# A change to a kernel

A Trainium2 kernel in raw Bass. Each change is traced through the code before it is run; then its result is given, and at the end why.

## The inputs

From the reference program:

~~~python
kernel_name = 'mk_perceiver_d2_seqx_r2_4e9af7'
~~~

The reference program's inputs, by name, type and shape:

~~~text
x: float32 [2, 128, 512]
ctx_1024: float32 [2, 2048, 512]
mask_Bx1xSxS2_ff0: float32 [2, 1, 128, 2048]
L0_xattn_cos: float32 [2048, 32]
L0_xattn_sin: float32 [2048, 32]
L0_xattn_ln_lat_g: float32 [512]
L0_xattn_ln_lat_b: float32 [512]
L0_xattn_ln_ctx_g: float32 [512]
L0_xattn_ln_ctx_b: float32 [512]
L0_xattn_Wq: float32 [512, 1024]
L0_xattn_Wkv: float32 [512, 2048]
L0_xattn_Wo: float32 [1024, 512]
L0_xattn_bo: float32 [512]
L0_attn_wq: float32 [512, 512]
L0_attn_bq: float32 [512]
L0_attn_wk: float32 [512, 512]
L0_attn_bk: float32 [512]
L0_attn_wv: float32 [512, 512]
L0_attn_bv: float32 [512]
L0_attn_wp: float32 [512, 512]
L0_attn_bp: float32 [512]
L0_ffn_weight: float32 [512, 512]
L1_xattn_wo_w: float32 [512, 512]
L1_xattn_wo_b: float32 [512]
L1_attn_query_mat: float32 [512, 16, 64]
L1_attn_key_mat: float32 [512, 16, 64]
L1_attn_value_mat: float32 [512, 16, 64]
L1_attn_linear_m1: float32 [1024, 512]
L1_ffn_W1: float32 [8, 512, 2048]
L1_ffn_b1: float32 [8, 2048]
L1_ffn_W2: float32 [8, 2048, 512]
L1_ffn_b2: float32 [8, 512]
L1_ffn_Wr: float32 [512, 8]
L1_ffn_br: float32 [8]
~~~

## The kernel

This version passes the check below. Parts that the changes do not touch are left out, as marked.

~~~python
from contextlib import ExitStack
import concourse.bass as bass
from concourse import mybir
F32 = mybir.dt.float32
F32R = mybir.dt.float32r
ACT = mybir.ActivationFunctionType
ALU = mybir.AluOpType
AX = mybir.AxisListType
P = 128
NB = 2
D = 512
KD = D // P
# ... lines 13 to 20 left out
NQ = 4
# ... lines 22 to 38 left out
def program(nc, I, out):
    top = ExitStack()
    with top:
# ... lines 42 to 81 left out
        with nc.Block() as block:
            @block.sync
            def _(sp):
                for b in range(NB):
                    sp.dma_start(resid[:, b, :], I["x"][b]).then_inc(consts_in, 16)
                sp.dma_start(ident[:], I["ident"]).then_inc(consts_in, 16)
            @block.vector
            def _(dve):
                dve.memset(ones_row[:], 1.0).then_inc(ones_set, 1)
        cross_attention_rotary(nc, I, locals())
        behind_cross_attention(nc, I, locals())
        stored = sem("stored")
        with nc.Block() as block:
            @block.sync
            def _(sp):
                for b in range(NB):
                    sp.dma_start(out[b], resid[:, b, :]).then_inc(stored, 16)
                sp.wait_ge(stored, 16 * NB)
def behind_cross_attention(nc, I, env):
    sem = env["sem"]
    place = env["place"]
    env["x1_k"] = place("x1_k", [P, 2, S], 141)
    env["x1_mask"] = place("x1_mask", [P, NB, S], 157)
    env["x1_val"] = place("x1_val", [P, 2, NCH, P], 173)
    env["sa1_wq"], env["sa1_wk"] = (place(f"sa1_{n}", [P, KD, 1024], kb) for n, kb in (("wq", 0), ("wk", 16)))
    env["sa1_wv"], env["sa1_wp"] = place("sa1_wv", [P, KD, 1024], 141), place("sa1_wp", [P, 8, D], 157)
    env["sa1_wp_in"] = sem("sa1_wp_in")
    env["w1_raw"], env["w2_raw"] = place("w1_raw", [P, 2, KD, 512], 32), place("w2_raw", [P, 2, 4, D], 48)
    env["w1_in"], env["w2_in"] = ([sem(f"{n}_in{r}") for r in range(2)] for n in ("w1", "w2"))
    env["mo_b2"] = place("mo_b2", [E_MOE, D], 138.5)
    latents(nc, I, env)
def cross_attention_rotary(nc, I, env):
    sem, sb_in, ps_in = env["sem"], env["sb_in"], env["ps_in"]
    resid, ident, ones_row = env["resid"], env["ident"], env["ones_row"]
    normed, normed_T, norm_both = env["normed"], env["normed_T"], env["norm_both"]
    consts_in = env["consts_in"]
    ln_stats, ln_mv, ln_var, ln_std, ln_rstd = (env["ln_" + n] for n in ("stats", "mv", "var", "std", "rstd"))
    ln_s = env["ln_sem"]
    NC = NB * 4
    NT = NC * NQ
    QT = 2 * TOK
    with ExitStack() as st:
# ... lines 124 to 130 stand in the diff
        s = {n: sem("x0_" + n) for n in names}
        s_wq, s_wk = ([s[f"{n}_in{i}"] for i in range(2)] for n in ("wq", "wk"))
        place = env["place"]
        NWB = 7
        wv_raw = place("wv_raw", [P, NWB, 2, 512], 0)
        wv_lo, wv_hi = (place(n, [P, NWB, 2, 512], kb, F32R) for n, kb in (("wv_lo", 0), ("wv_hi", 28)))
        wk_raw = place("wk_raw", [P, 2, KD, 256], 56)
        wk_lo, wk_hi = (place(n, [P, 2, KD, 256], kb, F32R) for n, kb in (("wk_lo", 56), ("wk_hi", 64)))
        ctx_full = place("ctx_full", [P, KD, 512], 72)
        s_lo, s_hi = (place(n, [P, KD, 512], kb, F32R) for n, kb in (("s_lo", 72), ("s_hi", 80)))
        wo = place("x0_wo", [P, 8, D], 72)
        slabs = sb_in(st, "slabs", [P, 88 * 256 + (env["floor"] - env["base"]) // 4])
        ctx_hi = sb_in(st, "ctx_hi", [P, 2, KD, 512], F32R)
        ctx_lo = sb_in(st, "ctx_lo", [P, 2, KD, 512], F32R)
        ctx_raw = sb_in(st, "ctx_raw", [P, 4, D])
        tabs = sb_in(st, "tabs", [P, 2, 512])
        vals = sb_in(st, "vals", [P, 4, H * DH0])
        q_T = sb_in(st, "q_T", [P, NQ, 2, TOK])
        turned = sb_in(st, "turned", [P, 2, 2, 512])
        part = sb_in(st, "part", [P, 2, 512])
        prob = sb_in(st, "prob", [P, 2, 4, 512])
        attn_first = sb_in(st, "attn_T0", [P, 8, P])
        ones = sb_in(st, "ones_col", [P, DH0])
        vecs = sb_in(st, "vecs", [P, 4 * KD])
        lat_g, lat_b = vecs[:, 0:KD], vecs[:, KD:2 * KD]
        ctx_g, ctx_b = vecs[:, 2 * KD:3 * KD], vecs[:, 3 * KD:4 * KD]
        cst = sb_in(st, "cst", [P, 4, 6])
        cmv = sb_in(st, "cmv", [P, 2, 4, 2])
        cva = sb_in(st, "cva", [P, 4])
        csd = sb_in(st, "csd", [P, 4])
        crs = sb_in(st, "crs", [P, 2, 4])
        xst = sb_in(st, "xst", [P, NB, 6])
        xmv = sb_in(st, "xmv", [P, NB, 2])
        xva = sb_in(st, "xva", [P, NB])
        xsd = sb_in(st, "xsd", [P, NB])
        xrs = sb_in(st, "xrs", [P, NB])
        wq = vals[:].rearrange("p c n -> p (c n)").rearrange("p (g k n) -> p g k n", g=NQ, k=KD)
        summed = norm_both[:].rearrange("p a n -> p (a n)").rearrange("p (h t) -> p h t", h=H)
        attn = attn_first[:], ctx_raw[:, 0:2, :].rearrange("p a d -> p (a d)").rearrange("p (k t) -> p k t", k=8)
        den = q_T[:].rearrange("p g a t -> p (g a) t")[:, :, 0:P]
        bo = env["causal"]
        a_of = {"A11": (0, 0, 0), "A12": (0, 1, 0), "A22": (0, 1, 1),
                "S2": (1, 0, 0), "S4": (1, 1, 0), "S3": (1, 0, 1), "S1": (1, 1, 1)}
        w_of = {"B11": 0, "T1": 1, "T2": 2, "T3": 3, "T4": 4, "B21": 5, "B22": 6}
        NWD = 5
        full = {n: ctx_full[:, 2 * kh:2 * kh + 2, 256 * th:256 * th + 256]
                for n, kh, th in (("A11", 0, 0), ("A12", 1, 0), ("A21", 0, 1), ("A22", 1, 1))}
        k_ps = ps_in(st, "k_ps", [P, 2, 512])
        u_ps = ps_in(st, "u_ps", [P, 4, 512])
        o_ps = ps_in(st, "o_ps", [P, 2, 512])
        block = st.enter_context(nc.Block())
        @block.sync
        def _(sp):
            def load_ctx(n):
                if n >= 1:
                    sp.wait_ge(s["ctp"], 4 * n)
                sp.dma_start(ctx_raw[:], I["ctx_rows"][n * 512:(n + 1) * 512, :]
                             .rearrange("(c p) d -> p c d", p=P)).then_inc(s["ctx_in"], 16)
            def load_tab(n):
                if n >= 1:
                    sp.wait_ge(s["rope"], 24 * n)
                c = n % 4
                sp.dma_start(tabs[:], I["rot_tabs"][c * P:(c + 1) * P, :]
                             .rearrange("p (a n) -> p a n", a=2)).then_inc(s["tab_in"], 16)
            def load_wq(g):
                sp.dma_start(wq[:, g, :, :], I["wq_rows"][g * P:(g + 1) * P, :]
                             .rearrange("p (k n) -> p k n", k=KD)).then_inc(s_wq[g // 2], 16)
            def load_wv(i, to):
                sp.dma_start(wv_raw[:, to, :, :], I["wv_rows"][i * P:(i + 1) * P, :]
                             .rearrange("p (k n) -> p k n", k=2)).then_inc(s["wv_in"], 16)
            def load_wk(t):
# ... lines 202 to 209 stand in the diff
                load_wq(g)
            load_wk(0)
            load_wk(1)
            load_tab(0)
            for i, to in ((0, "B11"), (2, "T3"), (3, "B22"), (1, "B21")):
                load_wv(i, w_of[to])
            load_ctx(1)
# ... lines 217 to 228 stand in the diff
            sp.wait_ge(s["bo_added"], NB)
            sp.dma_start(env["causal"][:], I["causal4"]).then_inc(env["small_in"], 16)
            sp.wait_ge(s["v_mm"], 2 * NWB * NC)
            sp.dma_start(wo[:], rows4("wo0")).then_inc(s["wo_in"], 16)
            for n, w in env["sa0_w"].items():
                sp.dma_start(w[:], rows4("sa0_" + n)).then_inc(env["sa0_w_in"], 16)
            sp.wait_ge(s["k_mm"], 2 * NT)
            for n in ("sa0_bias", "sa0_bp", "sa0_bv", "sa0_rc", "sa0_rs"):
                sp.dma_start(env[n][:], I[n]).then_inc(env["sa0_w_in"], 16)
            sp.dma_start(env["sgn_w"][:], rows4("sgn_w")).then_inc(env["sa0_w_in"], 16)
        def stats(dve, n):
            dve.wait_ge(s["ctx_in"], 16 * (n + 1))
            for c in range(4):
                dve.bn_stats(cst[:, c, :], ctx_raw[:, c, :]).then_inc(s["c_step"], 1)
        def spread(dve, n):
            dve.wait_ge(s["c_step"], 13 * n + 4)
            for c in range(4):
                dve.bn_aggr(cmv[:, n % 2, c, :], cst[:, c, :]).then_inc(s["c_step"], 1)
            dve.wait_ge(s["c_step"], 13 * n + 8)
            dve.tensor_scalar(cva[:], cmv[:, n % 2, :, 1], EPS, None, ALU.add).then_inc(s["c_var"], 1)
        def center(dve, n):
            dve.wait_ge(s["c_std"], n + 1)
            dve.reciprocal(crs[:, n % 2, :], csd[:]).then_inc(s["c_step"], 1)
            dve.wait_ge(s["c_step"], 13 * n + 9)
            for c in range(4):
                dve.tensor_scalar(ctx_raw[:, c, :], ctx_raw[:, c, :], cmv[:, n % 2, c, 0:1],
                                  crs[:, n % 2, c:c + 1], ALU.subtract, ALU.mult).then_inc(s["c_step"], 1)
        def root(act, n):
            act.wait_ge(s["c_var"], n + 1)
            act.activation(csd[:], cva[:], ACT.Sqrt).then_inc(s["c_std"], 1)
        @block.vector
        def _(dve):
            def low_v(j):
                dve.wait_ge(s["part_hi"], j + 3 if j else 1)
                dve.wait_ge(s["prepared"], (2, 3, 5, 5, 5)[j])
                dve.tensor_tensor(wv_lo[:, j, :, :], wv_raw[:, j, :, :], wv_hi[:, j, :, :],
                                  ALU.subtract).then_inc(s["part_lo"], 1)
            def low_k(t):
                dve.wait_ge(s["wk_hi"], t + 1)
                dve.tensor_tensor(wk_lo[:, t % 2, :, :], wk_raw[:, t % 2, :, :], wk_hi[:, t % 2, :, :],
                                  ALU.subtract).then_inc(s["wk_lo"], 1)
            def sums(n):
                dve.wait_ge(s["csplit"], 4 * n + 4)
                for m, (dst, a, b, op) in enumerate((("A22", "A21", "A22", ALU.add), ("A21", "A11", "A21", ALU.subtract),
                                                     ("A11", "A22", "A11", ALU.subtract),
                                                     ("A12", "A12", "A11", ALU.subtract))):
                    if m:
                        dve.wait_ge(s["part_sum"], 4 * n + m)
                    dve.tensor_tensor(full[dst], full[a], full[b], op).then_inc(s["part_sum"], 1)
            def low_s(n):
                for u in range(2):
                    dve.wait_ge(s["part_hi"], NWB + 2 * n + u + 1)
                    ks = slice(2 * u, 2 * u + 2)
                    dve.tensor_tensor(s_lo[:, ks, :], ctx_full[:, ks, :], s_hi[:, ks, :],
                                      ALU.subtract).then_inc(s["part_lo"], 1)
            def add_products(n, ip):
# ... lines 285 to 287 left out
                dve.wait_ge(s["v_kept"], 2 * v + 1)
                dve.wait_ge(s["v_mm"], NWB * v + 2)
                dve.tensor_tensor(c12, u_ps[:, 1, :], c11, ALU.add).then_inc(s["v_sum"], 1)
                dve.wait_ge(s["v_mm"], NWB * v + 3)
                dve.wait_ge(s["v_sum"], 5 * v + 1)
                dve.tensor_tensor(c22, u_ps[:, 2, :], c12, ALU.add).then_inc(s["v_sum"], 1)
                dve.wait_ge(s["v_mm"], NWB * v + 4)
                dve.wait_ge(s["v_sum"], 5 * v + 2)
                dve.tensor_tensor(c22, u_ps[:, 3, :], c22, ALU.add).then_inc(s["v_sum"], 1)
                dve.wait_ge(s["v_mm"], NWB * v + 6)
                dve.tensor_tensor(c21, u_ps[:, 2, :], c12, ALU.add).then_inc(s["v_sum"], 1)
                dve.wait_ge(s["v_mm"], NWB * v + 7)
                dve.tensor_tensor(c12, u_ps[:, 3, :], c12, ALU.add).then_inc(s["v_sum"], 1)
# ... lines 301 to 307 left out
                dve.wait_ge(s["k_mm"], 2 * t + 1)
                dve.tensor_tensor(turned[:, r, 0, :], k_ps[:, 0, :], cos, ALU.mult).then_inc(s["rope"], 1)
                dve.tensor_tensor(turned[:, r, 1, :], k_ps[:, 0, :], sin, ALU.mult).then_inc(s["rope"], 1)
            def turn_second(t):
                r = t % 2
                cos, sin = tabs[:, 0, :], tabs[:, 1, :]
                dve.wait_ge(s["k_mm"], 2 * t + 2)
                if t >= 1:
                    dve.wait_ge(s["rope"], 6 * t)
                dve.tensor_tensor(part[:, 0, :], k_ps[:, 1, :], sin, ALU.mult).then_inc(s["rope"], 1)
                dve.tensor_tensor(part[:, 1, :], k_ps[:, 1, :], cos, ALU.mult).then_inc(s["rope"], 1)
                dve.wait_ge(s["rope"], 6 * t + 3)
                dve.tensor_tensor(turned[:, r, 0, :], turned[:, r, 0, :], part[:, 0, :],
                                  ALU.subtract).then_inc(s["rope"], 1)
                dve.wait_ge(s["rope"], 6 * t + 4)
                dve.tensor_tensor(turned[:, r, 1, :], turned[:, r, 1, :], part[:, 1, :],
                                  ALU.add).then_inc(s["rope"], 1)
            def clip(t):
                for i in range(4):
                    dve.wait_ge(s["exped"], 4 * t + i + 1)
                    dve.tensor_scalar(prob[:, t % 2, i, :], prob[:, t % 2, i, :], LO_CLIP, HI_CLIP,
                                      ALU.max, ALU.min).then_inc(s["clipped"], 1)
            def add(b):
                dve.wait_ge(s["y"], b + 1)
                dve.wait_ge(s["bo_added"], b + 1)
                dve.tensor_tensor(resid[:, b, :], k_ps[:, b, :], resid[:, b, :], ALU.add).then_inc(s["added"], 1)
            dve.memset(ones[:], 1.0).then_inc(env["ones_set"], 1)
            dve.wait_ge(consts_in, 48)
            step = Chain(dve, s["x_step"])
            for b in range(NB):
                step(dve.bn_stats(xst[:, b, :], resid[:, b, :]))
            for b in range(NB):
                step(dve.bn_aggr(xmv[:, b, :], xst[:, b, :]))
            dve.tensor_scalar(xva[:], xmv[:, :, 1], 1.0 + EPS, EPS * EPS, ALU.mult, ALU.add).then_inc(s["x_var"], 1)
            dve.wait_ge(s["x_std"], 1)
            step(dve.reciprocal(xrs[:], xsd[:]))
            for b in range(NB):
                dve.tensor_scalar(normed[:, b, :], resid[:, b, :], xmv[:, b, 0:1], xrs[:, b:b + 1],
                                  ALU.subtract, ALU.mult).then_inc(s["x_ln"], 1)
            stats(dve, 0)
# ... lines 348 to 380 stand in the diff
                    dve.wait_ge(s["bo_in"], 16)
                    for b in range(NB):
                        dve.tensor_tensor(resid[:, b, :], resid[:, b, :], bo[:], ALU.add).then_inc(s["bo_added"], 1)
                if t == 18:
                    dve.wait_ge(s["den_out"], 2)
                    for u in range(2):
                        half = den[:, 4 * u:4 * u + 4, :]
                        dve.reciprocal(half, half).then_inc(s["recip"], 1)
                if t == 19:
                    for u in range(2):
                        dve.wait_ge(s["recip"], u + 1)
                        dve.wait_ge(s["o_out"], u + 1)
                        half = attn[0][:, 4 * u:4 * u + 4, :]
                        dve.tensor_tensor(half, half, den[:, 4 * u:4 * u + 4, :], ALU.mult).then_inc(s["normalised"], 1)
            for k in range(8):
                if k % 4 == 0:
                    dve.wait_ge(s["weighed"], NT - 2 if k == 0 else NT)
                cols = slice((k % 4) * P, (k % 4) * P + P)
                dve.wait_ge(s["den_mm"], 2 + k // 4 + 1)
                dve.reciprocal(den[:, k, :], u_ps[:, 2 + k // 4, cols]).then_inc(s["recip"], 1)
                dve.wait_ge(s["recip"], 2 + k + 1)
                dve.tensor_tensor(attn[1][:, k, :], o_ps[:, k // 4, cols], den[:, k, :],
                                  ALU.mult).then_inc(s["normalised"], 1)
                if k == 4:
                    add(0)
                    dve.wait_ge(s["added"], 1)
                    dve.bn_stats(ln_stats[:, 0, :], resid[:, 0, :]).then_inc(ln_s["ln_step"], 1)
                elif k == 5:
                    dve.wait_ge(ln_s["ln_step"], 1)
                    dve.bn_aggr(ln_mv[:, 0, :], ln_stats[:, 0, :]).then_inc(ln_s["ln_step"], 1)
                    dve.wait_ge(ln_s["ln_step"], 2)
                    dve.tensor_scalar(ln_var[:, 0:1], ln_mv[:, 0, 1:2], EPS, None, ALU.add).then_inc(ln_s["var"], 1)
            dve.wait_ge(ln_s["std"], 1)
            dve.reciprocal(ln_rstd[:, 0:1], ln_std[:, 0:1]).then_inc(ln_s["ln_step"], 1)
            dve.wait_ge(ln_s["ln_step"], 3)
            dve.tensor_scalar(normed[:, 0, :], resid[:, 0, :], ln_mv[:, 0, 0:1], ln_rstd[:, 0:1],
                              ALU.subtract, ALU.mult).then_inc(ln_s["ln"], 1)
            add(1)
        @block.scalar
        def _(act):
# ... lines 421 to 426 left out
            def high_k(t):
                act.wait_ge(s_wk[t % 2], 16 * (t // 2 + 1))
                if t >= 2:
                    act.wait_ge(s["k_mm"], 2 * (t - 1))
                act.activation(wk_hi[:, t % 2, :, :], wk_raw[:, t % 2, :, :], ACT.Copy).then_inc(s["wk_hi"], 1)
# ... lines 432 to 436 left out
            def context(n, k, bank):
                i = 4 * n + k
                act.wait_ge(s["ctp"], i + 1)
                if n >= 1:
                    act.wait_ge(s["v_mm"], 2 * NWB * n)
                if n >= 2:
                    act.wait_ge(s["k_mm"], 8 * (n - 1))
                for dst in (ctx_full[:, k, :], ctx_hi[:, n % 2, k, :]):
                    ins = act.activation(dst, u_ps[:, bank, :], ACT.Identity, bias=ctx_b[:, k:k + 1],
                                         scale=ctx_g[:, k:k + 1])
                ins.then_inc(s["cfull"], 1)
            def queries(g):
                act.wait_ge(s["q_mm"], g + 1)
                act.activation(q_T[:, g, :, :], k_ps[:, g % 2, :].rearrange("p (a t) -> p a t", a=2), ACT.Copy,
                               scale=0.125).then_inc(s["q_out"], 1)
            def keep_products(n, ip):
                v = 2 * n + ip
                c11 = vals[:, ip, 0:512]
                act.wait_ge(s["v_mm"], NWB * v + 1)
                if n >= 1:
                    act.wait_ge(s["weighed"], 4 * n)
                act.activation(c11, u_ps[:, 0, :], ACT.Copy).then_inc(s["v_kept"], 1)
                act.wait_ge(s["v_sum"], 5 * v + 1)
                act.wait_ge(s["v_mm"], NWB * v + 5)
                act.activation(c11, u_ps[:, 0, :], ACT.Copy).then_inc(s["v_kept"], 1)
            def exponent(t):
                for i in range(4):
                    act.wait_ge(s["score"], 4 * t + i + 1)
                    if t >= 2:
                        act.wait_ge(s["weighed"], t - 1)
                        act.wait_ge(s["summed"], 4 * (t - 1))
                    act.activation(prob[:, t % 2, i, :], u_ps[:, i, :], ACT.Exp).then_inc(s["exped"], 1)
            act.wait_ge(s["x_var"], 1)
            act.activation(xsd[:], xva[:], ACT.Sqrt).then_inc(s["x_std"], 1)
            act.wait_ge(s["vecs_in"], 16)
            for k in range(KD):
                act.wait_ge(s["xT"], k // 2 + 1)
                act.activation(normed_T[:, k, :], k_ps[:, k // 2, (k % 2) * TOK:(k % 2 + 1) * TOK], ACT.Identity,
                               bias=lat_b[:, k:k + 1], scale=lat_g[:, k:k + 1]).then_inc(s["xT_out"], 1)
            root(act, 0)
            queries(0)
            for k in range(KD):
                context(0, k, k)
# ... lines 480 to 489 stand in the diff
                    for k in range(KD):
# ... lines 491 to 497 stand in the diff
                        high_v(w)
                if t < NT and r == 0:
                    high_s(n)
                if t == 18:
                    for u in range(2):
                        act.wait_ge(s["weighed"], 16)
                        act.activation(attn[0][:, 4 * u:4 * u + 4, :],
                                       o_ps[:, u, :].rearrange("p (a t) -> p a t", a=4),
                                       ACT.Copy).then_inc(s["o_out"], 1)
                    for u in range(2):
                        act.wait_ge(s["den_mm"], u + 1)
                        act.activation(den[:, 4 * u:4 * u + 4, :], u_ps[:, 2 + u, :].rearrange("p (a t) -> p a t", a=4),
                                       ACT.Copy).then_inc(s["den_out"], 1)
                if t < NT and r == 2:
                    keep_products(n, 1)
                if t >= 1:
                    exponent(t - 1)
                if t < NT and r == 1:
                    keep_products(n, 0)
            act.wait_ge(ln_s["var"], 1)
            act.activation(ln_std[:, 0:1], ln_var[:, 0:1], ACT.Sqrt).then_inc(ln_s["std"], 1)
            act.wait_ge(ln_s["T"], 1)
            act.activation(normed_T[:, :, 0:P], u_ps[:, 0, :].rearrange("p (k t) -> p k t", k=KD),
                           ACT.Copy).then_inc(ln_s["T_out"], 1)
        @block.gpsimd
        def _(pool):
            def split(n, k):
                i = 4 * n + k
                pool.wait_ge(s["cfull"], i + 1)
                pool.tensor_tensor(ctx_lo[:, n % 2, k, :], ctx_full[:, k, :], ctx_hi[:, n % 2, k, :],
                                   ALU.subtract).then_inc(s["csplit"], 1)
            def add_up(t):
                n, g = t // 4, t % 4
                to = summed[:, 4 * g:4 * g + 4, :]
                pool.wait_ge(s["clipped"], 4 * t + 4)
                if t == 16:
                    pool.wait_ge(s["den_mm"], 2)
                for j in range(4 if t < NT - 1 else 2):
                    src = prob[:, t % 2, :, j * P:(j + 1) * P]
# ... lines 537 to 561 left out
            for t in range(NT + 1):
                n, r = t // 4, t % 4
                ahead = t < NT and n + 1 < NC
# ... lines 565 to 586 left out
        def _(pe):
# ... lines 588 to 596 left out
            def queries(g):
                pe.wait_ge(s_wq[g // 2], 32)
                if g < 2:
                    pe.wait_ge(s["xT_out"], KD)
                else:
                    pe.wait_ge(s["q_out"], g - 1)
                for a in range(2):
                    for k in range(KD):
                        ins = pe.matmul(k_ps[:, g % 2, a * TOK:(a + 1) * TOK], wq[:, g, k, a * P:(a + 1) * P],
                                        normed_T[:, k, :], start=(k == 0), stop=(k == KD - 1))
                ins.then_inc(s["q_mm"], 1)
            def product(n, ip, a, w, bank, start, stop):
                src, kh, th = a_of[a]
                rows = slice(256 * th + ip * P, 256 * th + ip * P + P)
                for kk in range(2):
                    k = 2 * kh + kk
                    hi, lo = ((ctx_hi[:, n % 2, k, rows], ctx_lo[:, n % 2, k, rows]),
                              (s_hi[:, k, rows], s_lo[:, k, rows]))[src]
                    for part_a, part_b in ((hi, wv_hi), (hi, wv_lo), (lo, wv_hi)):
                        ins = pe.matmul(u_ps[:, bank, :], part_a, part_b[:, w_of[w], kk, :],
                                        start=(start and kk == 0 and part_a is hi and part_b is wv_hi),
                                        stop=(stop and kk == 1 and part_a is lo), skip_group_check=True)
                ins.then_inc(s["v_mm"], 1)
            def values(n, ip):
                v = 2 * n + ip
                if ip == 1:
                    pe.wait_ge(s["v_sum"], 5 * v)
                    pe.wait_ge(s["v_kept"], 2 * v)
                for bank, (a, w) in enumerate((("A11", "B11"), ("S2", "T2"), ("S3", "T3"), ("S1", "T1"))):
                    if ip == 0:
                        pe.wait_ge(s["exped"], 16 * n + bank + 1)
                    if n == 0 and ip == 0:
                        pe.wait_ge(s["part_lo"], (1, 3, 4, 4)[bank])
                    if bank == 1:
                        pe.wait_ge(s["part_lo"], NWD + 2 * n + 2)
                    if v == 9 and bank >= 2:
                        pe.wait_ge(s["den_out"], bank - 1)
                    product(n, ip, a, w, bank, True, True)
                pe.wait_ge(s["v_kept"], 2 * v + 1)
                pe.wait_ge(s["prepared"], 7)
                product(n, ip, "A12", "B21", 0, False, True)
                pe.wait_ge(s["v_sum"], 5 * v + 2)
                product(n, ip, "A22", "T4", 2, False, True)
                pe.wait_ge(s["v_sum"], 5 * v + 3)
                product(n, ip, "S4", "B22", 3, False, True)
# ... lines 642 to 648 stand in the diff
                        pe.wait_ge(s["q_out"], 4)
                if t >= 1:
                    pe.wait_ge(s["rope"], 6 * (t - 1) + 2 * a + 2)
                for k in range(KD):
                    ins = split_matmul(pe, k_ps[:, a, :], wk_hi[:, t % 2, k, a * P:(a + 1) * P],
                                       wk_lo[:, t % 2, k, a * P:(a + 1) * P], ctx_hi[:, n % 2, k, :],
                                       ctx_lo[:, n % 2, k, :], k == 0, k == KD - 1)
                ins.then_inc(s["k_mm"], 1)
            def scores(t):
                n, g = t // 4, t % 4
                b = n // 4
                pe.wait_ge(s["rope"], 6 * t + 6)
                if t == 0:
                    pe.wait_ge(s["cfull"], KD)
                else:
                    pe.wait_ge(s["exped"], 4 * t)
                if t % 4 == 1:
                    pe.wait_ge(s["v_sum"], 10 * (n + 1))
                    pe.wait_ge(s["v_kept"], 4 * (n + 1))
                if t % 4 == 2 and n + 1 < NC:
                    pe.wait_ge(s["cfull"], 4 * (n + 1) + 4)
                for j in range(4):
                    cols = slice(j * P, (j + 1) * P)
                    for a in range(2):
                        for i in range(4):
                            rows = slice(32 * i, 32 * i + 32)
                            ins = pe.matmul(u_ps[:, i, cols], turned[rows, t % 2, a, cols],
                                            q_T[rows, g, a, b * P:(b + 1) * P], start=(a == 0), stop=(a == 1))
                            if j == 3 and a == 1:
                                ins.then_inc(s["score"], 1)
            def weigh(t):
                n, g = t // 4, t % 4
                c = n % 4
                pe.wait_ge(s["clipped"], 4 * t + 4)
                if g == 0:
                    pe.wait_ge(s["v_sum"], 10 * (n + 1))
                    pe.wait_ge(s["v_kept"], 4 * (n + 1))
                if t == 16:
                    pe.wait_ge(s["o_out"], 2)
                for j in range(4):
# ... lines 689 to 696 left out
            def denominators(b):
                by_pair = summed.rearrange("p (a r) t -> p a r t", r=2)
                for u in range(2):
                    pe.wait_ge(s["summed"], 64 if b == 0 else 4 * (NT - 2) if u == 0 else 4 * (NT - 1) + 2)
# ... lines 701 to 704 left out
                    if rest:
                        for j in (2, 3):
                            for i in range(4):
                                r, col = i % 2, (2 + i // 2) * P
                                ins = pe.matmul(u_ps[64 * r:64 * r + 64, 3, col:col + P], ones[:],
                                                prob[:, (NT - 1) % 2, i, j * P:(j + 1) * P], start=False,
# ... lines 711 to 730 left out
            queries(0)
            for k in range(KD):
                transposes(0, k, k)
            queries(1)
            queries(2)
            queries(3)
            for t in range(NT + 1):
                n, r = t // 4, t % 4
                if t < NT:
                    if r == 3 and n + 1 < NC:
# ... lines 741 to 743 left out
                    if t == 18:
                        pe.wait_ge(s["v_sum"], 5 * 9)
# ... lines 746 to 753 left out
                if t < NT and r == 1:
                    values(n, 0)
            pe.wait_ge(s["rope"], 6 * NT)
# ... lines 757 to 759 left out
            weigh(NT - 1)
            pe.wait_ge(s["exped"], 4 * NT)
# ... lines 762 to 768 left out
def latents(nc, I, env):
    sem, ps_in, place = env["sem"], env["ps_in"], env["place"]
    resid, ident, ones_row, normed, normed_T = (env[n] for n in ("resid", "ident", "ones_row", "normed", "normed_T"))
    ln_stats, ln_mv, ln_var, ln_std, ln_rstd = (env["ln_" + n] for n in ("stats", "mv", "var", "std", "rstd"))
# ... lines 773 to 783 left out
    x = {n: sem("x1_" + n) for n in
         ("score", "gate", "masked", "top", "exped", "pT", "act_out", "dve_out", "pv", "den", "spread",
# ... lines 786 to 801 left out
    wr, br, b1, before = (env["mo_small"][n] for n in ("wr", "br", "b1", "before"))
# ... lines 803 to 812 left out
    with ExitStack() as st:
# ... lines 814 to 882 left out
        def _(sp):
            def load_keys(n):
                if n >= 2:
                    sp.wait_ge(x["score"], 4 * (4 * (n - 2) + 4))
                sp.dma_start(k_raw[:, n % 2, :], I["ctx_T"][n * P:(n + 1) * P, :]).then_inc(s_k[n % 2], 16)
            def load_values(n):
                if n >= 2:
                    sp.wait_ge(x["pv"], 4 * (n - 2) + 4)
                sp.dma_start(val[:, n % 2, :, :], I["ctx_heads"][n * P:(n + 1) * P, :]
                             .rearrange("p (c n) -> p c n", c=NCH)).then_inc(s_v[n % 2], 16)
            rows = lambda n: I[n].rearrange("(k p) n -> p k n", p=P)
            for n in range(2):
                load_keys(n)
                sp.dma_start(mask[:, n, :], I["mask"][n]).then_inc(s_m[n], 16)
# ... lines 897 to 900 left out
            sp.dma_start(wo_row[:], I["wo1_row"]).then_inc(w_in, 16)
            sp.dma_start(env["mo_b2"][:], I["b2"]).then_inc(env["small_in"], 16)
# ... lines 903 to 915 left out
            for U in range(2):
                for raw, name, got in ((env["w1_raw"], "w1", env["w1_in"]), (env["w2_raw"], "w2", env["w2_in"])):
                    sp.dma_start(raw[:, U, :, :], I[name][U * P:(U + 1) * P, :]
                                 .rearrange("p (k n) -> p k n", k=4)).then_inc(got[U], 16)
            def load(e, j):
                U = e * NU + j
                sp.wait_ge(mo["w1_lo"], U - 1)
                sp.dma_start(w1_raw[:, j % 2, :, :], I["w1"][bass.ds(U * P, P), :]
                             .rearrange("p (k n) -> p k n", k=KD)).then_inc(s1[j % 2], 16)
                sp.wait_ge(mo["w2_lo"], U - 1)
                sp.dma_start(w2_raw[:, j % 2, :, :], I["w2"][bass.ds(U * P, P), :]
# ... lines 927 to 934 left out
        def _(pool):
# ... lines 936 to 949 left out
            for b in range(NB):
                for n in (1, 3):
# ... lines 952 to 954 left out
                    part_of = sc1[:, b, n * D:(n + 1) * D].rearrange("p (h t) -> p h t", h=4)
                    pool.tensor_tensor(part_of, part_of, rden1[:, b, 4 * n:4 * n + 4].unsqueeze(2)
                                       .broadcast_to([P, 4, P]), ALU.mult).then_inc(a1["scaled_pool"], 1)
        @block.tensor
        def _(pe):
# ... lines 960 to 1022 left out
            def signs(j, b, ks):
                pe.wait_ge(s["T_out"], j + 1)
                pe.wait_ge(s["signed"], 1)
                for part_of in (sg_hi, sg_lo):
                    if part_of is sg_lo:
                        pe.wait_ge(s["sg_lo"], b + 1)
                    for k in ks:
                        ins = pe.matmul(bk[b][:, 1, :], part_of[b][:, k, :], sgn_r[:, k, :],
                                        start=(k == 0 and part_of is sg_hi), stop=(k == KD - 1 and part_of is sg_lo))
# ... lines 1032 to 1089 left out
            def widen(n):
                pe.wait_ge(x["spread"], n + 1)
# ... lines 1092 to 1323 left out
            with pe.Fori(0, E // 2 - 1) as i:
                for half in range(2):
                    expert(i * 2 + half + 1, 1 - half)
            expert(E - 1, 1, last=True)
        @block.scalar
        def _(act):
# ... lines 1330 to 1358 left out
            def exp(i):
                n, half, a = i // 8, i % 8 // 4, i % 4
                if i % 8 == 0:
                    act.wait_ge(x["top"], n + 1)
                    if n >= 2:
                        act.wait_ge(x["spread"], n - 1)
                cut = x_sc[:, n % 2, a, half * (S // 2):(half + 1) * (S // 2)]
                act.activation(cut, cut, ACT.Exp, bias=x_neg[:, n % 2, a:a + 1],
                               accum_out=x_den[:, n % 2, half, a:a + 1]).then_inc(x["exped"], 1)
# ... lines 1368 to 1397 left out
            def high_norm1(b):
                act.wait_ge(s["T_out"], 7 + b)
                half = slice(b * P, (b + 1) * P)
                act.activation(n_hi[:, :, half], normed_T[:, :, half], ACT.Copy).then_inc(a1["n_hi"], 1)
# ... lines 1402 to 1516 left out
        def _(dve):
# ... lines 1518 to 1608 left out
            def denominators(n):
# ... lines 1610 to 1617 left out
                dve.tensor_copy(x_wide[:, o, :].rearrange("p (a d) -> p a d", a=4),
                                x_rden[:, o, :].unsqueeze(2).broadcast_to([P, 4, DHS])).then_inc(x["spread"], 1)
            def normalise(n):
                b, g = n // 4, n % 4
                half = x_T[:, g, b * P:(b + 1) * P]
                dve.wait_ge(x["wide_out"], n + 1)
                dve.tensor_tensor(half, half, o_ps[:, n % 2, 0:P], ALU.mult).then_inc(x["normed"], 1)
# ... lines 1625 to 1633 left out
            def scaled1(b, n):
                dve.wait_ge(a1["exped"], 16 * b + 4 * n + 4)
                dve.reciprocal(rden1[:, b, 4 * n:4 * n + 4], den1[:, b, 4 * n:4 * n + 4]).then_inc(a1["recip"], 1)
                if n % 2 == 0:
                    dve.wait_ge(a1["recip"], 4 * b + n + 1)
                    part_of = sc1[:, b, n * D:(n + 1) * D].rearrange("p (h t) -> p h t", h=4)
                    dve.tensor_tensor(part_of, part_of, rden1[:, b, 4 * n:4 * n + 4].unsqueeze(2)
# ... lines 1641 to 1651 left out
            def low_norm1(b):
                dve.wait_ge(a1["n_hi"], b + 1)
                half = slice(b * P, (b + 1) * P)
                dve.tensor_tensor(n_lo[:, :, half], normed_T[:, :, half], n_hi[:, :, half],
# ... lines 1656 to 1703 left out
            def low_x(b):
                dve.wait_ge(mo["x_hi"], b + 1)
                part_of = slice(b * P, (b + 1) * P)
                dve.tensor_tensor(x_lo[:, :, part_of], bk[1][:, 2 + b, :].rearrange("p (k t) -> p k t", k=KD),
                                  x_hi[:, :, part_of], ALU.subtract).then_inc(mo["x_lo"], 1)
# ... lines 1709 to 1866 left out
            with dve.Fori(0, E // 2 - 1) as i:
                for half in range(2):
                    e = i * 2 + half
                    for j in range(NU):
                        unit(e + 1, j)
                        if j == 0:
                            combine(e, half)
# ... lines 1874 to 1878 left out
def kernel(**inputs):
# ... lines 1880 to 1889 left out
    wq, wk = quads(halves(x["L0_xattn_Wq"])), quads(halves(x["L0_xattn_Wkv"][:, :1024]))
    wv = x["L0_xattn_Wkv"][:, 1024:].reshape(2, 2, 128, 2, 512).transpose(3, 0, 2, 1, 4).reshape(4 * 128, 1024)
    tab = lambda a: np.tile(a.T.reshape(32, 4, 512).transpose(1, 0, 2), (1, 4, 1)).reshape(4 * 128, 512)
    def twice(row):
        a = np.zeros((128, row.size), np.float32)
        a[0] = a[32] = row
        return a
    theta = 1.0 / np.float32(10000.0) ** (np.float32(2.0) * np.arange(16, dtype=np.float32) / np.float32(32))
    angle = np.arange(128, dtype=np.float32)[:, None] * theta[None, :].astype(np.float32)
    rope = np.cos(angle).astype(np.float32), np.sin(angle).astype(np.float32)
    arrays = {
        "x": x["x"], "ident": np.eye(128, dtype=np.float32), "vecs": vecs, "wq_rows": wq,
        "rot_tabs": np.concatenate([tab(x["L0_xattn_cos"]), tab(x["L0_xattn_sin"])], axis=1),
        "ctx_rows": x["ctx_1024"].reshape(4096, 512),
        "wk_rows": wk, "wv_rows": wv, "wo0": x["L0_xattn_Wo"],
        "bo0": np.tile(x["L0_xattn_bo"], (128, 1)),
        "causal4": np.tile(np.where(np.tril(np.ones((128, 128), bool)), 0, MASKED).astype(np.float32), (1, 4)),
        "sa0_wq": x["L0_attn_wq"].T, "sa0_wk": x["L0_attn_wk"].T, "sa0_wv": x["L0_attn_wv"].T,
        "sa0_wp": x["L0_attn_wp"].T,
        "sa0_bias": twice(np.concatenate([x["L0_attn_bq"], x["L0_attn_bk"]])),
        "sa0_bp": np.tile(x["L0_attn_bp"], (128, 1)), "sa0_bv": x["L0_attn_bv"].reshape(4, 128).T,
        "sa0_rc": np.tile(rope[0], (1, 32)), "sa0_rs": np.tile(rope[1], (1, 32)),
        "sgn_w": x["L0_ffn_weight"].T,
        "mask": x["mask_Bx1xSxS2_ff0"].reshape(2, 128, 2048),
        "ctx_T": x["ctx_1024"].transpose(0, 2, 1).reshape(1024, 2048),
        "ctx_heads": x["ctx_1024"].reshape(2, 16, 128, 4, 128).transpose(0, 3, 2, 1, 4).reshape(1024, 2048),
        "wo1": x["L1_xattn_wo_w"].T, "wo1_row": x["L1_xattn_wo_b"][None],
        "sa1_wq": x["L1_attn_query_mat"].reshape(512, 1024), "sa1_wk": x["L1_attn_key_mat"].reshape(512, 1024),
        "sa1_wv": x["L1_attn_value_mat"].reshape(512, 1024), "sa1_wp": x["L1_attn_linear_m1"],
        "w1": x["L1_ffn_W1"].reshape(8, 4, 128, 4, 512).transpose(0, 3, 2, 1, 4).reshape(4096, 2048),
        "w2": x["L1_ffn_W2"].reshape(8, 4, 4, 128, 512).transpose(0, 1, 3, 2, 4).reshape(4096, 2048),
        "b1": x["L1_ffn_b1"].reshape(128, 128).T, "b2": x["L1_ffn_b2"],
        "wr": x["L1_ffn_Wr"].reshape(4, 128, 8).transpose(1, 0, 2), "br": x["L1_ffn_br"][None],
        "before": np.tile(np.tril(np.ones((8, 8), np.float32), -1).reshape(1, 64), (128, 1)),
    }
    nc = bacc.Bacc("TRN2", target_bir_lowering=False, num_devices=1)
    aps, named = {}, {}
    for name, a in arrays.items():
        a = np.ascontiguousarray(a)
# ... lines 1929 to 1934 stand in the diff
~~~

## The check

Each version is built for the chip and then run in the instruction-level simulator with its race detector on. The run must end, and the outputs must be finite and agree with the reference within bounds. A version can fail by a data race, a semaphore race, a deadlock, NaN or inf, wrong values, a read of memory that it has not written, or a refusal by the build. The simulator fills memory that was never written with NaN and refuses most reads of bytes that still belong to an earlier tile.

## Change 1, to the kernel above

~~~diff
--- before.py
+++ after.py
@@ -124,7 +124,7 @@
         names = ("vecs_in", "wq_in0", "wq_in1", "ctx_in", "tab_in", "wv_in", "wk_in0", "wk_in1", "wo_in",
                  "x_step", "x_var", "x_std", "x_ln", "xT", "xT_out", "q_mm", "q_out",
                  "c_step", "c_var", "c_std", "ctp", "cfull", "csplit", "part_sum", "part_hi", "part_lo",
-                 "wk_hi", "wk_lo", "v_mm", "v_kept", "v_sum",
+                 "wk_hi", "wk_lo", "wk_kept", "v_mm", "v_kept", "v_sum",
                  "k_mm", "rope", "score", "exped", "clipped",
                  "summed", "weighed", "o_out", "den_mm", "den_out", "recip", "normalised", "y", "added", "bo_in",
                  "bo_added", "rounded", "prepared")
@@ -202,8 +202,19 @@
                 g = t % 4
                 if t >= 2:
                     sp.wait_ge(s["k_mm"], 2 * (t - 1))
-                sp.dma_start(wk_raw[:, t % 2, :, :], I["wk_rows"][g * P:(g + 1) * P, :]
-                             .rearrange("p (k n) -> p k n", k=KD)).then_inc(s_wk[t % 2], 16)
+                    sp.wait_ge(s["wk_kept"], 32 * min(t - 1, 4))
+                if t < 4:
+                    sp.dma_start(wk_raw[:, t % 2, :, :], I["wk_rows"][g * P:(g + 1) * P, :]
+                                 .rearrange("p (k n) -> p k n", k=KD)).then_inc(s_wk[t % 2], 16)
+                    return
+                for half, part_of in ((0, wk_hi), (1024, wk_lo)):
+                    sp.dma_start(part_of[:, t % 2, :, :].bitcast(F32), I["wk_parts"][g * P:(g + 1) * P, half:half + 1024]
+                                 .rearrange("p (k n) -> p k n", k=KD)).then_inc(s_wk[t % 2], 16)
+            def keep_wk(t):
+                sp.wait_ge(s["wk_lo"], t + 1)
+                for half, part_of in ((0, wk_hi), (1024, wk_lo)):
+                    sp.dma_start(I["wk_parts"][t * P:(t + 1) * P, half:half + 1024].rearrange("p (k n) -> p k n", k=KD),
+                                 part_of[:, t % 2, :, :].bitcast(F32)).then_inc(s["wk_kept"], 16)
             sp.dma_start(vecs[:], I["vecs"]).then_inc(s["vecs_in"], 16)
             load_ctx(0)
             for g in range(NQ):
@@ -217,12 +228,16 @@
             sp.dma_start(bo[:], I["bo0"]).then_inc(s["bo_in"], 16)
             for name, t_in in env["mo_small"].items():
                 sp.dma_start(t_in[:], I[name]).then_inc(env["small_in"], 16)
+            keep_wk(0)
+            keep_wk(1)
             for t in range(1, NT):
                 n, r = t // 4, t % 4
+                if r == 0:
+                    load_tab(n)
                 if t + 1 < NT:
                     load_wk(t + 1)
-                if r == 0:
-                    load_tab(n)
+                if t < 3:
+                    keep_wk(t + 1)
                 if r == 3 and n + 2 < NC:
                     load_ctx(n + 2)
             rows4 = lambda n: I[n].rearrange("(k p) n -> p k n", p=P)
@@ -348,33 +363,34 @@
             spread(dve, 0)
             center(dve, 0)
             low_k(0)
+            low_k(1)
             for t in range(NT + 1):
                 n, r = t // 4, t % 4
                 if t < NT:
-                    if r == 0:
-                        sums(n)
+                    if t in (1, 2):
+                        low_k(t + 1)
                     if r == 2 and n + 1 < NC:
                         center(dve, n + 1)
-                    if t + 1 < NT:
-                        low_k(t + 1)
                     turn_first(t)
                     if r == 2:
                         add_products(n, 1)
                     turn_second(t)
-                    if r == 3 and n + 2 < NC:
-                        stats(dve, n + 2)
+                    if t == 0:
+                        sums(0)
+                    if r == 3 and n + 1 < NC:
+                        sums(n + 1)
+                    if r == 0:
+                        if t == 0:
+                            for j in range(NWD):
+                                low_v(j)
+                        low_s(n)
+                        if n + 1 < NC:
+                            stats(dve, n + 1)
                 if t >= 1:
                     clip(t - 1)
                 if t < NT:
-                    if t == 0:
-                        for j in range(NWD):
-                            low_v(j)
-                    if r == 0:
-                        low_s(n)
-                        if t == 0:
-                            stats(dve, 1)
-                        if n + 1 < NC:
-                            spread(dve, n + 1)
+                    if r == 0 and n + 1 < NC:
+                        spread(dve, n + 1)
                     if r == 1:
                         add_products(n, 0)
                 if t == 11:
@@ -480,10 +496,11 @@
             queries(1)
             high_k(0)
             queries(2)
+            high_k(1)
             high_v("B11")
             high_v("B21")
+            queries(3)
             high_v("B22")
-            queries(3)
             for t in range(NT + 1):
                 n, r = t // 4, t % 4
                 if t < NT and r == 3 and n + 1 < NC:
@@ -491,7 +508,7 @@
                         context(n + 1, k, k)
                 if t < NT and r == 2 and n + 1 < NC:
                     root(act, n + 1)
-                if t + 1 < NT:
+                if t in (1, 2):
                     high_k(t + 1)
                 if t == 0:
                     for w in ("T1", "T2", "T3", "T4"):
@@ -642,7 +659,10 @@
             def project(t, a):
                 n = t // 4
                 if a == 0:
-                    pe.wait_ge(s["wk_lo"], t + 1)
+                    if t < 4:
+                        pe.wait_ge(s["wk_lo"], t + 1)
+                    else:
+                        pe.wait_ge(s_wk[t % 2], 32 * (t // 2))
                     if t % 4 == 0:
                         pe.wait_ge(s["csplit"], 4 * n + 4)
                     if t == 0:
@@ -1929,6 +1949,7 @@
         named["in_" + name] = a
         aps[name] = nc.dram_tensor("in_" + name, a.shape, mybir.dt.from_np(a.dtype), kind="ExternalInput").ap()
     out = nc.dram_tensor("out_x", (2, 128, 512), F32, kind="ExternalOutput").ap()
+    aps["wk_parts"] = nc.dram_tensor("wk_parts", (4 * 128, 2048), F32, kind="Internal").ap()
     program(nc, aps, out)
     r = run_bass_kernel_spmd(nc, [named], core_ids=[0])
     return r.results[0]["out_x"]
~~~

### Trace

1. The hunks, in order.
 - Hunk 1 adds semaphore `wk_kept`.
 - Hunk 2, `load_wk`: a `wk_kept` wait for t >= 2; raw load only for t < 4; otherwise two DMAs from DRAM `wk_parts` into `wk_hi` and `wk_lo`. New `keep_wk(t)` stores both parts, +16 each.
 - Hunk 3: `keep_wk(0)`, `keep_wk(1)` before the sync loop; `load_tab` ahead of `load_wk`; `keep_wk(t + 1)` at t = 1, 2.
 - Hunk 4, vector queue: `low_k` only for 0 to 3; `sums(n + 1)` at r == 3; `low_v`, `low_s`, `stats(n + 1)` ahead of `clip`.
 - Hunks 5 and 6, scalar queue: `high_k(1)` early, `queries(3)` before `high_v("B22")`, `high_k(t + 1)` only at t = 1, 2.
 - Hunk 7: `project` waits on `s_wk` for t >= 4.
 - Hunk 8: `wk_parts`, (512, 2048) F32, Internal.

2. Placement. `wk_raw` and `wk_lo` both sit at 56 KiB, each 2*4*256*4 = 8192 bytes per partition; `wk_hi` sits at 64 KiB, same size. Loading raw slot 0 therefore overwrites `wk_lo` slot 0. Each half of a `wk_parts` row is 1024 floats = 4*256, which matches the slot. No SBUF grows.

3. Do the `s_wk` counts agree? Slot 0: t = 0 gives 16, t = 2 gives 32, t = 4 gives 64, t = 6 gives 96. `project` asks `32 * (t // 2)`: 64 at t = 4, 96 at t = 6, 512 at t = 32-type counts by the same rule; slot 1 asks 64 at t = 5. Each wait asks for the full total issued so far on its slot, and the next load of that slot waits `k_mm` of the earlier projection. `high_k(2)` asks 32, and `load_wk(4)` is held behind `k_mm` >= 6, which follows `high_k(2)`. These counts close. The example at t = 32 is beyond NT = 32 and should be struck; the last is t = 31, slot 1, asking 480 = 32 + 14*32.

4. Vector order. `c_step` per context chunk is 4 + 4 + 1 + 4 = 13; `stats(1)`, `spread(1)` at t = 0, `center(1)` at t = 2, `stats(2)` at t = 4 keep the order that `13 * n + 4` assumes. `stats(2)` needs `ctx_in` 48; `load_ctx(2)` is issued at sync t = 3 after `ctp` 8. It arrives.

5. Can `sums(1)` at t = 3 stall? It needs `csplit` 8, hence `context(1)` on the scalar queue at t = 3, hence `v_mm` 14 and the transposes. `add_products(0, 1)` at t = 2 feeds those. `clip(2)` comes after `sums(1)`; whether the gpsimd queue places `split` before `add_up(2)` is in lines left out, so nothing is claimed from it. Overwriting `ctx_full` is guarded by `context`'s `v_mm` wait and by `sums`'s `csplit` wait.

6. Start-up cycle? `keep_wk(1)` waits `wk_lo` 2, which needs `low_k(1)`, `high_k(1)` and `load_wk(1)`; that load is issued ahead on the sync queue, as are the wq and ctx loads. `load_wk(2)` waits `k_mm` 2, from `project(0)`, needing only `wk_lo` 1. `keep_wk(2)` waits `wk_lo` 3: `high_k(2)` at scalar t = 1 needs `load_wk(2)`, which is already issued. No cycle in the printed lines. `load_tab(1)` before `load_wk(5)` waits `rope` 24, turns 0 to 3, which need only weights 0 to 3.

7. Operand legality. The stores and reloads go through `.bitcast(F32)` on both sides, so neither casts; a casting DMA would need gpsimd, as the Trainium skill's DMA page states. Values stored are the already rounded F32R parts. Whether the builder objects to an F32R matmul operand filled by such a DMA is not stated in the Trainium skill.

8. Does each `wk_kept` wait name its own stores? `keep_wk(0)` issues two DMAs (+16, +16) and `keep_wk(1)` issues two more on the same semaphore. Between them stands only `sp.wait_ge(s["wk_lo"], t + 1)`; no line waits for the first pair to land. At sync t = 1, `load_wk(2)` runs `sp.wait_ge(s["wk_kept"], 32 * min(t - 1, 4))`, that is 32. By then all four stores are issued and the total they can reach is 64. 32 can be made of both of `keep_wk(1)`'s increments, of one from each pair, or of partial engine counts.

9. Does the shared sync queue order them? The Trainium skill's "DMA: Bandwidth & Descriptors" says completion is not FIFO per issuing engine, and that with two DMAs in flight on one semaphore a lower threshold can pass before the earlier DMA has landed. So 32 does not mean that `keep_wk(0)` finished.

10. Does another wait cover it? `k_mm` >= 2 shows that the TensorE reads of slot 0 ended, and `wk_lo` >= 1 that the parts were made. Neither speaks of the stores. After the wait, `load_wk(2)` writes `wk_raw` slot 0, the same bytes that the low store of `keep_wk(0)` reads; `high_k(2)` later writes `wk_hi` slot 0, read by the other store.

11. Later trips. `load_wk(3)` asks 64 with `keep_wk(2)` already issued (total 96); `load_wk(4)` asks 96 with `keep_wk(3)` issued (total 128), and it both overwrites slot 0 and reads rows 0 to 127 of `wk_parts`. From `load_wk(5)` the wait asks 128, the whole total, which is sound. The semaphore split by parity in `s_wk` has no counterpart in `wk_kept`.

12. Weighing. The ambiguous wait at `load_wk(2)` is met first and exists on every schedule, since all four stores precede it on the sync queue. The likely report is a semaphore race on `wk_kept`; a data race on the slot bytes is second, and unseen gpsimd order and the builder's F32R rules remain as smaller doubts.

Verdict before the run: it fails with a semaphore race (chance of passing: 14 in 100).

### Result

The version failed with a semaphore race.

~~~text
SemaphoreRace: SP (I-128) waits for semaphore $139 x0_wk_kept >= 32, which can be met by SP (I-121) (incremented it to 16), SP (I-122) (incremented it to 32) and also by SP (I-124) (incremented it to 48), SP (I-125) (incremented it to 64): on hardware the wait may pass after either.
~~~

## Trying a fix

Step 8 found it: `load_wk(2)` (I-128) waits `wk_kept` >= 32, meant for `keep_wk(0)` (I-121, I-122), while `keep_wk(1)` (I-124, I-125) is in flight. Step 11 shows the same slip for t = 3 and 4; asking each time for the issued total mends all three.

~~~diff
--- before.py
+++ after.py
@@ -203,5 +203,5 @@
                 if t >= 2:
                     sp.wait_ge(s["k_mm"], 2 * (t - 1))
-                    sp.wait_ge(s["wk_kept"], 32 * min(t - 1, 4))
+                    sp.wait_ge(s["wk_kept"], 32 * min(t, 4))
                 if t < 4:
                     sp.dma_start(wk_raw[:, t % 2, :, :], I["wk_rows"][g * P:(g + 1) * P, :]
~~~

The waits become 64, 96 and 128 at t = 2, 3 and 4, each the whole total issued so far, and later stores are issued after the wait. No cycle is added, since the awaited stores already stand ahead on the sync queue. Hidden risks are a second fault in the vector queue, where `sums(n + 1)` precedes `clip` and the pool order is left out, and the values reloaded from `wk_parts`. Chance of passing: 80 in 100.

The patched version passed the check.

The run confirms that asking 64, 96 and 128 closes the race and leaves no second fault for this check; the patched version was not run on a chip. The patch cures the fault and keeps the change. It asks more order than slot reuse needs: `load_wk(2)` now also waits for `keep_wk(1)`'s stores. Counters split by parity, as in `s_wk`, would avoid that, but no run tried them.

## Why change 1 failed

When DMAs share a completion semaphore, an increment that a wait does not count is safe only when ordered after the wait or after the increments it counts, and the later pair of stores was ordered after neither. Before the change the weight parts were never stored, so TensorE was their last reader and the `k_mm` wait alone protected the slot.

On a chip too, increments of `keep_wk(1)`'s stores can fill the wait.

The trace in hindsight. Steps 8 and 9 decided it, and step 11's 64 of 96 and 96 of 128 recount correctly.

Step 6 is false in "needing only `wk_lo` 1": `project(0)` also waits `csplit` 4 and `q_out` 4. Its "need only weights 0 to 3" is also too narrow, since those turns stand on the vector queue behind waits such as `v_mm` in `add_products`. Neither supplies a cycle. Step 7's "on both sides" is wrong for the DRAM side: only the SBUF operands carry `.bitcast(F32)`, and `wk_parts` is declared F32, so its conclusion that nothing casts holds.

Step 5 left the gpsimd order open because those lines are left out, and step 7 left open the F32R operands filled by DMA. The patched version settles both for this check. The data race ranked second in step 12 does not appear there: the 64, 96 and 128 waits cover every store before its slot is rewritten.

To carry over. When DMAs share a completion semaphore, compare each wait with the total that may have been issued when it is met. A smaller value shows that the earlier DMAs have landed only if the later increments are ordered after theirs, for instance because the later DMAs were issued behind a wait for the earlier ones.
